# A change to a kernel

A Trainium2 kernel in Tile. Each change is traced through the code before it is run; then its result is given, and at the end why.

## The inputs

The reference program's inputs, by name, type and shape:

~~~text
x: float32 [4, 1024, 256]
ctx_1024: float32 [4, 77, 256]
itok_BxS2_4_31999: int32 [4, 77]
ctxb_2048x64: float32 [4, 77, 64]
mask_1x1xSxS2_if1: int32 [1, 1, 1024, 77]
mask_BxSxS2_bk0: bool [4, 1024, 77]
L0_xattn_A: float32 [64, 64]
L0_xattn_Bmat: float32 [256, 64]
L0_xattn_Cmat: float32 [64, 256]
L0_xattn_W_in: float32 [256, 256]
L0_xattn_b_in: float32 [256]
L0_xattn_W_qkv: float32 [768, 256]
L0_xattn_b_qkv: float32 [768]
L0_xattn_W_o: float32 [256, 256]
L0_xattn_b_o: float32 [256]
L0_xattn_W_prog: float32 [256, 64]
L0_xattn_b_prog: float32 [256]
L0_xattn_g1: float32 [256]
L0_xattn_beta1: float32 [256]
L0_xattn_g2: float32 [256]
L0_xattn_beta2: float32 [256]
L1_xattn_ln_g: float32 [256]
L1_xattn_ln_b: float32 [256]
L1_xattn_wq: float32 [256, 1024]
L1_xattn_bq: float32 [1024]
L1_xattn_wkv: float32 [256, 2048]
L1_xattn_bkv: float32 [2048]
L1_xattn_wo: float32 [1024, 256]
L1_xattn_bo: float32 [256]
L2_xattn_Wq: float32 [256, 256]
L2_xattn_bq: float32 [256]
L2_xattn_Wk: float32 [256, 256]
L2_xattn_bk: float32 [256]
L2_xattn_Wv: float32 [256, 256]
L2_xattn_bv: float32 [256]
L2_xattn_Wo: float32 [256, 256]
L2_xattn_bo: float32 [256]
L2_xattn_ln_g: float32 [256]
L2_xattn_ln_b: float32 [256]
L3_xattn_qn_w: float32 [256]
L3_xattn_qn_b: float32 [256]
L3_xattn_cn_w: float32 [256]
L3_xattn_cn_b: float32 [256]
L3_xattn_n2_w: float32 [256]
L3_xattn_n2_b: float32 [256]
L3_xattn_q_w: float32 [256, 256]
L3_xattn_kv_w: float32 [256, 512]
L3_xattn_proj_w: float32 [256, 256]
L3_xattn_proj_b: float32 [256]
L3_xattn_fc1_w: float32 [256, 1024]
L3_xattn_fc1_b: float32 [1024]
L3_xattn_fc2_w: float32 [1024, 256]
L3_xattn_fc2_b: float32 [256]
~~~

## The kernel

This version passes the check below.

~~~python
from contextlib import ExitStack
import concourse.bass as bass
import concourse.tile as tile
from concourse import mybir
from concourse.masks import make_identity
from concourse._compat import with_exitstack
F32 = mybir.dt.float32
FR = mybir.dt.float32r
BF = mybir.dt.bfloat16
I32 = mybir.dt.int32
U8 = mybir.dt.uint8
AF = mybir.ActivationFunctionType
ALU = mybir.AluOpType
AX = mybir.AxisListType
PSUM = bass.MemoryType.PSUM
DRAM = bass.MemoryType.DRAM
NB, T, D, NK = 4, 1024, 256, 77
EPS = 1e-5
SL = 16
SC = T // SL
SW = (SC + 1) * 2
ROUNDS = 6
NEG = -3.38e38
NT = 2
TB = NT * 128
WA, LA, WB, LB = 6, 2, 4, 10
NX, NE = 6, 4
NCH = 5
ROWS = [128, 128, 128, 128, 104]
def pieces(lo, hi):
    return list(range(lo // 128, (hi - 1) // 128 + 1))
def rounds_of(groups):
    out = []
    for i in range(max(len(g) for g in groups)):
        for j, g in enumerate(groups):
            if i < len(g):
                out.append((j, g[i], i == 0, i == len(g) - 1))
    return out
@with_exitstack
def body(ctx: ExitStack, tc: tile.TileContext, w, out, stop_after=None):
    nc = tc.nc
    pe, dve, act, pool, sp = nc.tensor, nc.vector, nc.scalar, nc.gpsimd, nc.sync
    def mk(p, shape, dt=F32, name="t", **kw):
        if name in SMALL and id(p) in BUFS:
            kw["bufs"] = 8
        elif "bufs" not in kw and name in BUFS.get(id(p), {}):
            kw["bufs"] = BUFS[id(p)][name]
        return p.tile(shape, dt, name=name, tag=kw.pop("tag", name), **kw)
    BUFS = {}
    SMALL = ("lnst", "lnmv", "lnrs", "rs_v", "rs_t", "rs_i", "mx", "sm", "r")
    psS = ctx.enter_context(tc.tile_pool(name="psS", bufs=2, space=PSUM))
    psT = ctx.enter_context(tc.tile_pool(name="psT", bufs=2, space=PSUM))
    psM = ctx.enter_context(tc.tile_pool(name="psM", bufs=2, space=PSUM))
    dr = ctx.enter_context(tc.tile_pool(name="dr", bufs=1, space=DRAM))
    cst = ctx.enter_context(tc.tile_pool(name="cst", bufs=1))
    rctx = ExitStack()
    scn = rctx.enter_context(tc.tile_pool(name="scn", bufs=1, side="right"))
    def bank():
        return psM.tile([128, 512], F32, name="pm", tag="pm")
    def tbank():
        return psT.tile([128, 512], F32, name="pt", tag="pt")
    def row(p, name):
        t = mk(p, [128, w[name].shape[0]], name="r_" + name)
        sp.dma_start(out=t, in_=w[name].partition_broadcast(128))
        return t
    def col(p, ap, n, name):
        t = mk(p, [128, n], name="c_" + name)
        sp.dma_start(out=t, in_=ap.rearrange("(c p) -> p c", p=128))
        return t
    def load_w(p, ap, name):
        c = ap.shape[0] // 128
        t = mk(p, [128, c, ap.shape[1]], name=name)
        sp.dma_start(out=t, in_=ap.rearrange("(c p) n -> p c n", p=128))
        return t
    def split(dst_hi, dst_lo, src):
        act.copy(dst_hi, src)
        dve.tensor_tensor(dst_lo, src, dst_hi, ALU.subtract)
    ident = mk(cst, [128, 128], name="ident")
    make_identity(nc, ident)
    identb = mk(cst, [128, 128], BF, name="identb")
    dve.tensor_copy(identb, ident)
    m8 = mk(cst, [128, 8], name="m8")
    dve.tensor_reduce(m8, ident.rearrange("p (h d) -> p h d", d=16), AX.X, ALU.add)
    m4 = mk(cst, [128, 4], name="m4")
    dve.tensor_reduce(m4, ident.rearrange("p (h d) -> p h d", d=32), AX.X, ALU.add)
    ones = mk(cst, [128, 128], name="ones")
    dve.memset(ones, 1.0)
    hm = mk(cst, [128, NCH, 8], name="hm")
    dve.memset(hm, 1.0)
    pool.affine_select(hm, hm, pattern=[[128, NCH], [-NK, 8]], base=0,
                       channel_multiplier=1, compare_op=ALU.is_ge, fill=0.0)
    pool.affine_select(hm, hm, pattern=[[-128, NCH], [NK, 8]], base=NK - 1,
                       channel_multiplier=-1, compare_op=ALU.is_ge, fill=0.0)
    causal = mk(cst, [128, NK], BF, name="causal")
    dve.memset(causal, 0.0)
    pool.affine_select(causal, causal, pattern=[[-1, NK]], base=0,
                       channel_multiplier=1, compare_op=ALU.is_ge, fill=NEG)
    def transpose_w(src, nchunk, dst, scale_col=None, k=1.0):
        for kc in range(2):
            for o in range(0, nchunk, 4):
                n = min(4, nchunk - o)
                ps = bank()
                for i in range(n):
                    pe.transpose(ps[:, i * 128:(i + 1) * 128],
                                 src[:, o + i, kc * 128:(kc + 1) * 128], ident)
                d = dst[:, kc, o * 128:(o + n) * 128]
                if scale_col is None and k == 1.0:
                    act.copy(d, ps[:, :n * 128])
                elif scale_col is None:
                    dve.tensor_scalar(d, ps[:, :n * 128], k, None, ALU.mult)
                else:
                    dve.tensor_scalar(d, ps[:, :n * 128], scale_col[:, kc:kc + 1], k,
                                      ALU.mult, ALU.mult)
    def col_times_w(wt, vec, n, out_t, k=1.0, add=None):
        ps = bank()
        for m in range(n):
            for kc in range(2):
                pe.matmul(ps[:, m:m + 1], lhsT=wt[:, kc, m * 128:(m + 1) * 128],
                          rhs=vec[:, kc:kc + 1], start=kc == 0, stop=kc == 1)
        if add is None:
            dve.tensor_scalar(out_t, ps[:, :n], k, None, ALU.mult)
        else:
            dve.tensor_tensor(out_t, ps[:, :n], add, ALU.add)
            if k != 1.0:
                dve.tensor_scalar(out_t, out_t, k, None, ALU.mult)
    def split_w(p, src, name):
        h = mk(p, list(src.shape), FR, name=name + "h")
        l = mk(p, list(src.shape), FR, name=name + "l")
        split(h, l, src)
        return h, l
    def mm3(o, a, b, start, stop):
        pe.matmul(o, lhsT=a[0], rhs=b[0], start=start, stop=False)
        pe.matmul(o, lhsT=a[0], rhs=b[1], start=False, stop=False)
        pe.matmul(o, lhsT=a[1], rhs=b[0], start=False, stop=stop)
    def rsqrt(p, y, var, n, rows):
        v = mk(p, [128, n], name="rs_v")[:rows]
        t = mk(p, [128, n], name="rs_t")[:rows]
        i = mk(p, [128, n], I32, name="rs_i")[:rows]
        dve.tensor_scalar(v, var, EPS, None, ALU.add)
        dve.tensor_scalar(i, v.bitcast(I32), 1, None, ALU.logical_shift_right)
        dve.tensor_scalar(y.bitcast(I32), i, -1.0, float(0x5F3759DF), ALU.mult, ALU.add)
        dve.tensor_scalar(v, v, -0.5, None, ALU.mult)
        for _ in range(3):
            dve.tensor_tensor(t, y, y, ALU.mult)
            dve.tensor_tensor(t, t, v, ALU.mult)
            dve.scalar_tensor_tensor(y, t, 1.5, y, ALU.add, ALU.mult)
    def ln_hat(p, src, n, rows=128, eng=None, name="xh"):
        st = mk(p, [128, n, 6], name="lnst")
        mv = mk(p, [128, n, 2], name="lnmv")
        rs = mk(p, [128, n], name="lnrs")
        xh = mk(p, [128, n, D], name=name)
        for i in range(n):
            dve.bn_stats(st[:rows, i], src[:rows, i])
            dve.bn_aggr(mv[:rows, i], st[:rows, i])
        rsqrt(p, rs[:rows], mv[:rows, :, 1], n, rows)
        for i in range(n):
            (eng or dve).tensor_scalar(xh[:rows, i], src[:rows, i], mv[:rows, i, 0:1],
                                       rs[:rows, i:i + 1], ALU.subtract, ALU.mult)
        return xh
    def to_T(xh):
        ps = bank()
        for kc in range(2):
            for i in range(NT):
                o = kc * TB + i * 128
                pe.transpose(ps[:, o:o + 128], xh[:, i, kc * 128:(kc + 1) * 128], ident)
        return ps.rearrange("p (c t) -> p c t", c=2)
    def to_T_split(p, xh, one=False):
        h = mk(p, [128, 2, TB], FR, name="xTh")
        l = mk(p, [128, 2, TB], FR, name="xTl")
        ps = to_T(xh)
        if one:
            act.activation(h, ps, AF.Identity, bias=ones[:, 0:1])
            dve.scalar_tensor_tensor(l, ps, 1.0, h, ALU.add, ALU.subtract)
        else:
            split(h, l, ps)
        return h, l
    def q_proj(p, wq, bq, xT):
        qh = mk(p, [128, 2, TB], FR, name="qTh")
        ql = mk(p, [128, 2, TB], FR, name="qTl")
        ps = bank().rearrange("p (m t) -> p m t", m=2)
        for m in range(2):
            sl = slice(m * 128, (m + 1) * 128)
            for kc in range(2):
                mm3(ps[:, m], (wq[0][:, kc, sl], wq[1][:, kc, sl]),
                    (xT[0][:, kc], xT[1][:, kc]), kc == 0, kc == 1)
        for m in range(2):
            act.activation(qh[:, m], ps[:, m], AF.Identity, bias=bq[:, m:m + 1])
            dve.scalar_tensor_tensor(ql[:, m], ps[:, m], bq[:, m:m + 1], qh[:, m], ALU.add, ALU.subtract)
        return qh, ql
    def stile():
        return psS.tile([128, 2, 512], F32, name="S", tag="S")
    def softmax_a(p, S, mult=None):
        sv = S[:, :, :308].rearrange("p j (h k) -> p j h k", k=NK)
        mx = mk(p, [128, 2, 4], name="mx")
        dve.tensor_reduce(mx, sv, AX.X, ALU.max)
        P = mk(p, [128, 8 * NK], name="P")
        pv = P.rearrange("p (j h k) -> p j h k", j=2, k=NK)
        dve.tensor_tensor(pv, sv, mx[:, :, :, None].broadcast_to([128, 2, 4, NK]), ALU.subtract)
        act.activation(P, P, AF.Exp)
        p8 = P.rearrange("p (h k) -> p h k", k=NK)
        if mult is not None:
            pool.tensor_tensor(p8, p8, mult[:, None, :].broadcast_to([128, 8, NK]), ALU.mult)
        return P
    def softmax_b(p, P, eps=None):
        p8 = P.rearrange("p (h k) -> p h k", k=NK)
        sm = mk(p, [128, 8], name="sm")
        dve.tensor_reduce(sm, p8, AX.X, ALU.add)
        if eps is not None:
            dve.tensor_scalar(sm, sm, eps, None, ALU.add)
        r = mk(p, [128, 8], name="r")
        dve.reciprocal(r, sm)
        pool.tensor_tensor(p8, p8, r[:, :, None].broadcast_to([128, 8, NK]), ALU.mult)
    def units(p, n, scores, done, eps=None, mult=None):
        P = {}
        for u in range(n + 2):
            if u >= 2:
                done(u - 2, P.pop(u - 2))
            if u < n:
                S = stile()
                scores(u, S)
                P[u] = softmax_a(p, S, mult(u) if mult else None)
            if 1 <= u <= n:
                softmax_b(p, P[u - 1], eps)
            if u < n + 1:
                yield
    def evac_T(eT, P, ti):
        for c0, n in ((0, 3), (3, 2)):
            tp = tbank()
            for c in range(c0, c0 + n):
                r = ROWS[c]
                pe.transpose(tp[:r, (c - c0) * 128:(c - c0) * 128 + 128], P[:, c * 128:c * 128 + r], ident)
            v = tp.rearrange("p (c t) -> p c t", t=128)
            if n == 3:
                act.copy(eT[:, c0:c0 + 3, ti * 128:(ti + 1) * 128], v[:, :3])
            else:
                act.copy(eT[:, 3, ti * 128:(ti + 1) * 128], v[:, 0])
                act.copy(eT[:104, 4, ti * 128:(ti + 1) * 128], v[:104, 1])
    def pv(ps, V, eT, off, groups):
        for g, c, st, en in rounds_of(groups):
            r = ROWS[c]
            o = off + g * 32
            pe.matmul(ps[32 * g:32 * g + 32, :], lhsT=V[:r, c, o:o + 32], rhs=eT[:r, c, :],
                      start=st, stop=en, tile_position=(0, 32 * g))
    def tokmm(ps, lhs, rhs, n):
        for t in range(NT):
            for c in range(n):
                pe.matmul(ps[:, t], lhsT=lhs(c, t), rhs=rhs(c), start=c == 0, stop=c == n - 1)
    def out_proj(oT, wo, xb, dst):
        ps = bank().rearrange("p (t d) -> p t d", d=D)
        tokmm(ps, lambda c, t: oT[:, c, t * 128:(t + 1) * 128], lambda c: wo[:, c], 2)
        dve.tensor_tensor(dst, ps, xb, ALU.add)
    def rowb(r):
        return r[:, None, :].broadcast_to([128, NT, D])
    def add_row(p, src, r, name="xb"):
        t = mk(p, [128, NT, D], name=name)
        pool.tensor_tensor(t, src, rowb(r), ALU.add)
        return t
    def toks(ap, b, i):
        return ap[b, i * TB:(i + 1) * TB].rearrange("(i p) d -> p i d", p=128)
    def drive(gens, width, lag):
        gens, live, n = list(gens), [], 0
        while gens or live:
            if gens and len(live) < width and n >= lag:
                live.append(gens.pop(0))
                n = 0
            n += 1
            for g in list(live):
                if next(g, 1) is not None:
                    live.remove(g)
            if not live:
                n = lag
    xcr = mk(scn, [128, 2, NB, NK], name="xcr")
    xch = mk(scn, [128, 2, NB, NK], name="xch")
    with tc.tile_pool(name="ctxp", bufs=2, side="right") as cp:
        for b in range(NB):
            ct = mk(cp, [128, 1, D], name="ct")
            sp.dma_start(out=ct[:NK, 0], in_=w["ctx_1024"][b])
            ch = ln_hat(cp, ct, 1, rows=NK, name="ch")
            ps = bank()
            for i, s in enumerate((ct, ch)):
                for kc in range(2):
                    o = (2 * i + kc) * 128
                    pe.transpose(ps[:, o:o + NK], s[:NK, 0, kc * 128:(kc + 1) * 128], ident[:NK, :NK])
            v = ps.rearrange("p (i c k) -> p i c k", i=2, k=128)
            act.copy(xcr[:, :, b], v[:, 0, :, :NK])
            dve.tensor_copy(xch[:, :, b], v[:, 1, :, :NK])
    def ctx_affine(p, g, b_):
        t = mk(p, [128, 2, NB, NK], name="cn")
        for kc in range(2):
            dve.tensor_scalar(t[:, kc], xch[:, kc], g[:, kc:kc + 1], b_[:, kc:kc + 1], ALU.mult, ALU.add)
        return t
    def k_blockdiag(p, cn, wk, bk, nh, mask, emit):
        pss = []
        for m in range(2):
            ps = bank()
            for kc in range(2):
                pe.matmul(ps[:, :NB * NK], lhsT=wk[:, kc, m * 128:(m + 1) * 128],
                          rhs=cn[:, kc].rearrange("p b k -> p (b k)"), start=kc == 0, stop=kc == 1)
            pss.append(ps)
        for b in range(NB):
            kf = mk(p, [128, 2, nh, NK], name="kf")
            for m in range(2):
                src = pss[m][:, b * NK:(b + 1) * NK][:, None, :].broadcast_to([128, nh, NK])
                mb = mask[:, :, None].broadcast_to([128, nh, NK])
                if bk is None:
                    dve.tensor_tensor(kf[:, m], src, mb, ALU.mult)
                else:
                    dve.scalar_tensor_tensor(kf[:, m], src, bk[:, m:m + 1], mb, ALU.add, ALU.mult)
            emit(b, kf.rearrange("p m h k -> p m (h k)"))
    def v_packed(p, cn, wv, voff, brow, dh, emit):
        nh = D // dh
        for b in range(NB):
            per = mk(p, [128, 2, 3, NK], name="per")
            pool.tensor_copy(per, cn[:, :, b][:, :, None, :].broadcast_to([128, 2, 3, NK]))
            pf = per.rearrange("p c r k -> p c (r k)")
            vp = mk(p, [128, NCH, D], name="vp")
            for c in range(NCH):
                o = (128 * c) % NK
                ps = bank()
                for kc in range(2):
                    pe.matmul(ps[:, :D], lhsT=pf[:, kc, o:o + 128], rhs=wv[:, kc, voff:voff + D],
                              start=kc == 0, stop=kc == 1)
                src = ps[:, :D]
                if brow is not None:
                    dve.tensor_tensor(vp[:, c], src, brow, ALU.add)
                    src = vp[:, c]
                g = nh // 8
                dve.tensor_tensor(vp[:, c].rearrange("p (g h d) -> p g h d", g=g, h=8),
                                  src.rearrange("p (g h d) -> p g h d", g=g, h=8),
                                  hm[:, c][:, None, :, None].broadcast_to([128, g, 8, dh]), ALU.mult)
            emit(b, vp)
    x1m_d = dr.tile([NB, T, D], F32, name="x1m_d")
    s_d = dr.tile([NB, 64, T], F32, name="s_d")
    Ut = mk(scn, [128, SL, SW], name="Ut")
    Z = mk(scn, [128, SL, SW], name="Z")
    AT = mk(cst, [128, 128], name="AT")
    A2 = mk(cst, [128, 128], name="A2")
    dve.memset(A2, 0.0)
    sp.dma_start(out=A2[0:64, 0:64], in_=w["L0_xattn_A"])
    sp.dma_start(out=A2[64:128, 64:128], in_=w["L0_xattn_A"])
    ps = bank()
    pe.transpose(ps[:, :128], A2, ident)
    act.copy(AT, ps[:, :128])
    dve.memset(Ut[:, SL - 1, 0:2], 0.0)
    dve.memset(Z[:, SL - 1, :], 0.0)
    with tc.tile_pool(name="wA", bufs=1, side="right") as wa, tc.tile_pool(name="bA", bufs=1, side="right") as ba:
        g1 = col(wa, w["L0_xattn_g1"], 2, "g1")
        be1 = col(wa, w["L0_xattn_beta1"], 2, "be1")
        g2 = col(wa, w["L0_xattn_g2"], 2, "g2")
        be2 = col(wa, w["L0_xattn_beta2"], 2, "be2")
        bqkv = col(wa, w["L0_xattn_b_qkv"], 6, "bqkv")
        bin_c = col(wa, w["L0_xattn_b_in"], 2, "bin")
        KA, VA = [None] * NB, [None] * NB
        woT = mk(wa, [128, 2, D], name="woT")
        wqT = mk(wa, [128, 2, D], name="wqT")
        bq = mk(wa, [128, 2], name="bq")
        wu = mk(wa, [128, 2, 64], name="wu")
        bu = mk(wa, [128, 1], name="bu")
        bo = row(wa, "L0_xattn_b_o")
        modr = mk(wa, [128, NB, D], name="modr")
        sc = 32 ** -0.5
        with tc.tile_pool(name="pA", bufs=1, side="right") as pa, tc.tile_pool(name="pA2", bufs=2, side="right") as pa2:
            wqkv = load_w(pa, w["L0_xattn_W_qkv"], "wqkv")
            wo = load_w(pa, w["L0_xattn_W_o"], "wo")
            win = load_w(pa, w["L0_xattn_W_in"], "win")
            bmat = load_w(pa, w["L0_xattn_Bmat"], "bmat")
            wprog = load_w(pa, w["L0_xattn_W_prog"], "wprog")
            wT = mk(pa, [128, 2, 768], name="wT")
            transpose_w(wqkv, 6, wT)
            transpose_w(wo, 2, woT)
            for kc in range(2):
                dve.tensor_scalar(wqT[:, kc], wT[:, kc, 0:D], g1[:, kc:kc + 1], sc, ALU.mult, ALU.mult)
            col_times_w(wT, be1, 2, bq, k=sc, add=bqkv[:, 0:2])
            wqA = split_w(wa, wqT, "wqA")
            vb = mk(pa, [128, 2, 128], name="vb")
            dve.tensor_copy(vb, bqkv[:, 4:6, None].broadcast_to([128, 2, 128]))
            ps = bank()
            for kc in range(2):
                pe.matmul(ps[:, :D], lhsT=vb[:, kc], rhs=woT[:, kc], start=kc == 0, stop=kc == 1)
            dve.tensor_tensor(bo, ps[:, :D], bo, ALU.add)
            bu_ps = bank()
            wu_raw = mk(pa, [128, 2, 64], name="wu_raw")
            ps = bank()
            for m in range(2):
                for kc in range(2):
                    pe.matmul(ps[:, m * 64:(m + 1) * 64], lhsT=win[:, kc, m * 128:(m + 1) * 128],
                              rhs=bmat[:, kc], start=kc == 0, stop=kc == 1)
            act.copy(wu_raw, ps[:, :128].rearrange("p (m s) -> p m s", s=64))
            for kc in range(2):
                dve.tensor_scalar(wu[:, kc], wu_raw[:, kc], g2[:, kc:kc + 1], None, ALU.mult)
            for q in (slice(0, 64), slice(64, 128)):
                for kc in range(2):
                    pe.matmul(bu_ps[q, 0:1], lhsT=bmat[:, kc], rhs=bin_c[:, kc:kc + 1], start=kc == 0, stop=False)
                for kc in range(2):
                    pe.matmul(bu_ps[q, 0:1], lhsT=wu_raw[:, kc], rhs=be2[:, kc:kc + 1], start=False, stop=kc == 1)
            act.copy(bu, bu_ps[:, 0:1])
            wpT = mk(pa, [64, D], name="wpT")
            ps = bank()
            for kc in range(2):
                pe.transpose(ps[:64, kc * 128:(kc + 1) * 128], wprog[:, kc], ident)
            act.copy(wpT, ps[:64, :D])
            bprog = row(pa, "L0_xattn_b_prog")
            for b in range(NB):
                cb = mk(pa2, [NK, 64], name="cb")
                sp.dma_start(out=cb, in_=w["ctxb_2048x64"][b])
                ps = bank()
                pe.matmul(ps[:64, 0:1], lhsT=cb, rhs=ones[:NK, 0:1], start=True, stop=True)
                pm = mk(pa2, [64, 128], name="pm_")
                dve.tensor_scalar(pm, ps[:64, 0:1].broadcast_to([64, 128]), 1.0 / NK, None, ALU.mult)
                ps = bank()
                pe.matmul(ps[:, :D], lhsT=pm, rhs=wpT, start=True, stop=True)
                dve.tensor_tensor(modr[:, b], ps[:, :D], bprog, ALU.add)
            cn0 = ctx_affine(pa, g1, be1)
            def emitK0(b, kf):
                h = mk(ba, [128, 2, 4 * NK], FR, name=f"KAh{b}")
                l = mk(ba, [128, 2, 4 * NK], FR, name=f"KAl{b}")
                split(h, l, kf)
                KA[b] = (h, l)
            def emitV0(b, vp):
                VA[b] = vp
            k_blockdiag(pa2, cn0, wT[:, :, D:2 * D], bqkv[:, 2:4], 4, m4, emitK0)
            v_pool = ba
            for b in range(NB):
                pass
            class _P:
                def __init__(self):
                    self.i = 0
                def tile(self, shape, dt, name, tag, **kw):
                    if tag == "vp":
                        self.i += 1
                        return ba.tile(shape, dt, name=f"vpA{self.i}", tag=f"vpA{self.i}")
                    return pa2.tile(shape, dt, name=name, tag=tag, **kw)
            v_packed(_P(), cn0, wT, 2 * D, None, 32, emitV0)
        with tc.tile_pool(name="kA", bufs=2, side="right") as k2:
            BUFS[id(k2)] = dict(xb=6, xh=4, xTh=3, xTl=3, qTh=3, qTl=3, P=6, x1=4, x2T=3, x1m=3, oT=3)
            def stream0(b, i):
                x4 = mk(k2, [128, NT, D], name="x4", bufs=6)
                sp.dma_start(out=x4, in_=toks(w["x"], b, i))
                xb = add_row(k2, x4, bo)
                xh = ln_hat(k2, x4, NT)
                yield
                xT = to_T_split(k2, xh)
                yield
                qT = q_proj(k2, wqA, bq, xT)
                yield
                eT = mk(k2, [128, NCH, TB], name="eT", bufs=3)
                def scores(u, S):
                    tk = slice(u * 128, (u + 1) * 128)
                    for j in range(2):
                        mm3(S[:, j, :308], (qT[0][:, j, tk], qT[1][:, j, tk]),
                            (KA[b][0][:, j], KA[b][1][:, j]), True, True)
                yield from units(k2, NT, scores, lambda u, P: evac_T(eT, P, u))
                yield
                oT = mk(k2, [128, 2, TB], name="oT")
                ps = bank().rearrange("p (u t) -> p u t", u=2)
                for u in range(2):
                    pv(ps[:, u], VA[b], eT, u * 128,
                       [pieces(NK * (4 * u + h), NK * (4 * u + h) + NK) for h in range(4)])
                act.copy(oT, ps)
                yield
                x1 = mk(k2, [128, NT, D], name="x1", bufs=3)
                out_proj(oT, woT, xb, x1)
                xh2 = ln_hat(k2, x1, NT)
                yield
                x2T = mk(k2, [128, 2, TB], name="x2T")
                act.copy(x2T, to_T(xh2))
                x1m = mk(k2, [128, NT, D], name="x1m")
                pool.tensor_tensor(x1m, x1, rowb(modr[:, b]), ALU.add)
                sp.dma_start(out=toks(x1m_d, b, i), in_=x1m)
                yield
                ph = slice(64 * (b // 2), 64 * (b // 2) + 64)
                ps = bank()
                for kc in range(2):
                    pe.matmul(ps[ph, :TB], lhsT=wu[:, kc], rhs=x2T[:, kc], start=kc == 0, stop=kc == 1)
                nch = TB // SL
                uv = Ut.rearrange("p j (c b) -> p b c j", b=2)[ph, b % 2, 1 + i * nch:1 + (i + 1) * nch, :]
                dve.tensor_scalar(uv, ps[ph, :TB].rearrange("p (c j) -> p c j", j=SL), bu[ph, 0:1], None, ALU.add)
            drive([stream0(b, i) for b in range(NB) for i in range(T // TB)], WA, LA)
    dG = dr.tile([NB, 128, 2, 2, 16 * NK], F32, name="dG")
    dVW = dr.tile([NB, 128, 10, D], F32, name="dVW")
    dK = [dr.tile([NB, 128, 2, 2, 8 * NK], F32, name=f"dK{l}") for l in (2, 3)]
    dV = [dr.tile([NB, 128, NCH, D], F32, name=f"dV{l}") for l in (2, 3)]
    csb = ctx.enter_context(tc.tile_pool(name="csb", bufs=1))
    wq2 = [mk(csb, [128, 2, D], FR, name=f"wq2{s}") for s in "hl"]
    wq3 = [mk(csb, [128, 2, D], FR, name=f"wq3{s}") for s in "hl"]
    f1 = [mk(csb, [128, 2, 1024], FR, name=f"f1{s}") for s in "hl"]
    wo2 = mk(csb, [128, 2, D], name="wo2")
    wo3 = load_w(csb, w["L3_xattn_proj_w"], "wo3")
    f2 = load_w(csb, w["L3_xattn_fc2_w"], "f2")
    bq2 = mk(csb, [128, 2], name="bq2")
    bq3 = mk(csb, [128, 2], name="bq3")
    bf1 = mk(csb, [128, 8], name="bf1")
    cmat = mk(csb, [64, D], name="cmat")
    sp.dma_start(out=cmat, in_=w["L0_xattn_Cmat"])
    bo1 = row(csb, "L1_xattn_bo")
    bo2 = row(csb, "L2_xattn_bo")
    g2r = row(csb, "L2_xattn_ln_g")
    b2r = row(csb, "L2_xattn_ln_b")
    bo3 = row(csb, "L3_xattn_proj_b")
    bf2 = row(csb, "L3_xattn_fc2_b")
    m2b = mk(csb, [128, 8, NK], BF, name="m2b")
    m2f = mk(csb, [128, 8, NK], name="m2f")
    def scan_round():
        for j in range(SL):
            ps = bank()
            pe.matmul(ps[:, :2 * SC], lhsT=AT, rhs=(Ut[:, SL - 1, 0:2 * SC] if j == 0 else Ut[:, j - 1, 2:SW]),
                      start=True, stop=False)
            pe.matmul(ps[:, :2 * SC], lhsT=AT, rhs=(Z[:, SL - 1, 0:2 * SC] if j == 0 else Z[:, j - 1, 2:SW]),
                      start=False, stop=True)
            act.activation(Z[:, j, 2:SW], ps[:, :2 * SC], AF.Silu)
    Sv = mk(scn, [128, (SC - 1) * 2], name="Sv")
    for r in range(ROUNDS):
        if r == ROUNDS - 1:
            dve.tensor_copy(Sv, Z[:, SL - 1, 2:2 * SC])
        scan_round()
    with tc.tile_pool(name="pB", bufs=1, side="right") as pb, tc.tile_pool(name="pB2", bufs=2, side="right") as pb2:
        mi = mk(pb, [128, 8, NK], I32, name="mi")
        sp.dma_start(out=mi, in_=w["mask_1x1xSxS2_if1"][0, 0].rearrange("(i p) k -> p i k", p=128))
        dve.tensor_copy(m2f, mi)
        dve.tensor_scalar(m2b, m2f, 0.0, -1e9, ALU.is_equal, ALU.mult)
        w2 = {}
        for n in ("Wq", "Wk", "Wv", "Wo"):
            t = mk(pb2, [128, 2, D], name="w2raw")
            sp.dma_start(out=t, in_=w["L2_xattn_" + n].rearrange("(c p) n -> p c n", p=128))
            w2[n] = wo2 if n == "Wo" else mk(pb, [128, 2, D], name="w2" + n)
            transpose_w(t, 2, w2[n], k=0.25 if n == "Wq" else 1.0)
        split(wq2[0], wq2[1], w2["Wq"])
        bqr = col(pb, w["L2_xattn_bq"], 2, "bq2r")
        dve.tensor_scalar(bq2, bqr, 0.25, None, ALU.mult)
        bk2 = col(pb, w["L2_xattn_bk"], 2, "bk2")
        bv2 = row(pb, "L2_xattn_bv")
        def emitK(l):
            def f(b, kf):
                h = mk(pb2, [128, 2, 2, 8 * NK], FR, name="kst")
                split(h[:, 0], h[:, 1], kf)
                sp.dma_start(out=dK[l][b], in_=h.bitcast(F32))
            return f
        def emitV(l):
            def f(b, vp):
                sp.dma_start(out=dV[l][b], in_=vp)
            return f
        k_blockdiag(pb2, xcr, w2["Wk"], bk2, 8, m8, emitK(0))
        v_packed(pb2, xcr, w2["Wv"], 0, bv2, 16, emitV(0))
        qn_w = col(pb, w["L3_xattn_qn_w"], 2, "qnw")
        qn_b = col(pb, w["L3_xattn_qn_b"], 2, "qnb")
        n2_w = col(pb, w["L3_xattn_n2_w"], 2, "n2w")
        n2_b = col(pb, w["L3_xattn_n2_b"], 2, "n2b")
        cnw = col(pb, w["L3_xattn_cn_w"], 2, "cnw")
        cnb = col(pb, w["L3_xattn_cn_b"], 2, "cnb")
        qw = load_w(pb, w["L3_xattn_q_w"], "qw")
        col_times_w(qw, qn_b, 2, bq3, k=0.25)
        for kc in range(2):
            dve.tensor_scalar(qw[:, kc], qw[:, kc], qn_w[:, kc:kc + 1], 0.25, ALU.mult, ALU.mult)
        split(wq3[0], wq3[1], qw)
        fw = load_w(pb, w["L3_xattn_fc1_w"], "fw")
        fb = col(pb, w["L3_xattn_fc1_b"], 8, "fb")
        col_times_w(fw, n2_b, 8, bf1, add=fb)
        for kc in range(2):
            dve.tensor_scalar(fw[:, kc], fw[:, kc], n2_w[:, kc:kc + 1], None, ALU.mult)
        split(f1[0], f1[1], fw)
        kvw = load_w(pb, w["L3_xattn_kv_w"], "kvw")
        cn3 = ctx_affine(pb2, cnw, cnb)
        k_blockdiag(pb2, cn3, kvw[:, :, 0:D], None, 8, m8, emitK(1))
        v_packed(pb2, cn3, kvw, D, None, 16, emitV(1))
    with tc.tile_pool(name="pC", bufs=1, side="right") as pb, tc.tile_pool(name="pC2", bufs=2, side="right") as pb2:
        lg = col(pb, w["L1_xattn_ln_g"], 2, "lg")
        lb = col(pb, w["L1_xattn_ln_b"], 2, "lb")
        lgr = row(pb, "L1_xattn_ln_g")
        lbr = row(pb, "L1_xattn_ln_b")
        dve.tensor_tensor(lbr, lbr, lgr, ALU.subtract)
        cn1 = ctx_affine(pb2, lg, lb)
        bqc = col(pb, w["L1_xattn_bq"], 8, "bq1")
        bkv = col(pb, w["L1_xattn_bkv"], 16, "bkv1")
        wq1 = load_w(pb, w["L1_xattn_wq"], "wq1")
        wq1T = mk(pb, [128, 8, D], name="wq1T")
        wtl = mk(pb, [128, 8], name="wtl")
        for m in range(8):
            ps = bank()
            for kc in range(2):
                pe.transpose(ps[:, kc * 128:(kc + 1) * 128], wq1[:, kc, m * 128:(m + 1) * 128], ident)
            tmp = mk(pb2, [128, D], name="wtmp")
            dve.tensor_tensor(tmp, ps[:, :D], lbr, ALU.mult)
            dve.tensor_reduce(wtl[:, m:m + 1], tmp, AX.X, ALU.add)
            dve.tensor_tensor(wq1T[:, m], ps[:, :D], lgr, ALU.mult)
        dve.tensor_tensor(wtl, wtl, bqc, ALU.add)
        dve.tensor_scalar(wtl, wtl, 1.0 / D, None, ALU.mult)
        for m in range(8):
            dve.tensor_scalar(wq1T[:, m], wq1T[:, m], wtl[:, m:m + 1], 0.125, ALU.add, ALU.mult)
        wkv = load_w(pb, w["L1_xattn_wkv"], "wkv")
        wo1 = load_w(pb, w["L1_xattn_wo"], "wo1")
        KT = mk(pb, [128, 8, NB, NK], name="KT")
        VT = mk(pb, [128, 8, NB, NK], name="VT")
        for m in range(16):
            ps = bank()
            for kc in range(2):
                pe.matmul(ps[:, :NB * NK], lhsT=wkv[:, kc, m * 128:(m + 1) * 128],
                          rhs=cn1[:, kc].rearrange("p b k -> p (b k)"), start=kc == 0, stop=kc == 1)
            d = (KT if m < 8 else VT)[:, m % 8].rearrange("p b k -> p (b k)")
            dve.tensor_scalar(d, ps[:, :NB * NK], bkv[:, m:m + 1], None, ALU.add)
        Kbd = mk(pb, [128, 8, 2, NK], name="Kbd")
        VS = 282
        Vbd = mk(pb, [128, 128 + 8 * VS], name="Vbd")
        dve.memset(Kbd, 0.0)
        dve.memset(Vbd, 0.0)
        Vv = Vbd[:, 128:].rearrange("p (m s) -> p m s", s=VS)
        for b in range(NB):
            for q in range(2):
                sl = slice(64 * q, 64 * q + 64)
                dve.tensor_copy(Kbd[sl, :, q, :], KT[sl, :, b, :])
                pool.tensor_copy(Vv[sl, :, q * NK:(q + 1) * NK], VT[sl, :, b, :])
            for kc in range(2):
                gst = mk(pb2, [128, 2, 16 * NK], FR, name="gst")
                for p0, n in ((0, 3), (3, 3), (6, 2)):
                    ps = bank()
                    for m in range(p0, p0 + n):
                        pe.matmul(ps[:, (m - p0) * 154:(m - p0 + 1) * 154],
                                  lhsT=wq1T[:, m, kc * 128:(kc + 1) * 128],
                                  rhs=Kbd[:, m].rearrange("p q k -> p (q k)"), start=True, stop=True)
                    split(gst[:, 0, p0 * 154:(p0 + n) * 154], gst[:, 1, p0 * 154:(p0 + n) * 154], ps[:, :n * 154])
                sp.dma_start(out=dG[b][:, :, kc], in_=gst.bitcast(F32))
            for u in range(2):
                vst = mk(pb2, [128, NCH, D], name="vst")
                for c in range(NCH):
                    ms = [m for m in range(4) if 154 * m < 128 * c + 128 and 154 * m + 154 > 128 * c]
                    ps = bank()
                    for i, m in enumerate(ms):
                        mm = 4 * u + m
                        o = 128 + mm * VS + 128 * c - 154 * m
                        pe.matmul(ps[:, :D], lhsT=Vbd[:, o:o + 128], rhs=wo1[:, mm],
                                  start=i == 0, stop=i == len(ms) - 1)
                    act.copy(vst[:, c], ps[:, :D])
                sp.dma_start(out=dVW[b][:, u * NCH:(u + 1) * NCH], in_=vst)
    ne = mk(scn, [128, (SC - 1) * 2], name="ne")
    nm = mk(scn, [128, 1], name="nm")
    fi = mk(scn, [1, 1], I32, name="fi")
    dve.tensor_tensor(ne, Sv, Z[:, SL - 1, 2:2 * SC], ALU.not_equal)
    dve.tensor_reduce(nm, ne, AX.X, ALU.max)
    ps = bank()
    pe.matmul(ps[:1, 0:1], lhsT=nm, rhs=ones[:, 0:1], start=True, stop=True)
    dve.tensor_copy(fi, ps[:1, 0:1])
    with tc.tile_critical():
        rv = nc.values_load(fi[0:1, 0:1], min_val=0, max_val=128)
    with tc.If(rv > 0):
        with tc.For_i(0, SC - ROUNDS, 1):
            scan_round()
    with tc.tile_pool(name="sout", bufs=1, side="right") as so:
        Sf = mk(so, [128, 2, T], name="Sf")
        zv = Z.rearrange("p j (c b) -> p b c j", b=2)
        uv = Ut.rearrange("p j (c b) -> p b c j", b=2)
        for b2 in range(2):
            dve.tensor_tensor(Sf[:, b2].rearrange("p (c j) -> p c j", j=SL), zv[:, b2, 1:, :], uv[:, b2, 1:, :],
                              ALU.add)
            for ph in range(2):
                sp.dma_start(out=s_d[2 * ph + b2], in_=Sf[64 * ph:64 * ph + 64, b2])
    rctx.close()
    with tc.tile_pool(name="bt", bufs=1) as bt, tc.tile_pool(name="kB", bufs=2) as k2:
        BUFS[id(k2)] = dict(x=5, xb=4, xh=2, xTh=4, xTl=4, P=6)
        batch = {}
        def load_batch(b):
            G = mk(bt, [128, 2, 2, 16 * NK], FR, name="G")
            sp.dma_start(out=G.bitcast(F32), in_=dG[b])
            VW = mk(bt, [128, 10, D], name="VW")
            sp.dma_start(out=VW, in_=dVW[b])
            m3u = mk(bt, [128, 8, NK], U8, name="m3u")
            sp.dma_start(out=m3u, in_=w["mask_BxSxS2_bk0"][b].rearrange("(i p) k -> p i k", p=128))
            m3b = mk(bt, [128, 8, NK], BF, name="m3b")
            dve.tensor_scalar(m3b, m3u, NEG, None, ALU.mult)
            batch[b] = dict(G=G, VW=VW, m3b=m3b)
        def load_kv(b, l):
            kt = mk(bt, [128, 2, 2, 8 * NK], FR, name=f"K{l}")
            sp.dma_start(out=kt.bitcast(F32), in_=dK[l][b])
            vt = mk(bt, [128, NCH, D], name=f"V{l}")
            sp.dma_start(out=vt, in_=dV[l][b])
            batch[b][l] = (kt, vt)
        def xt(name="x"):
            return mk(k2, [128, NT, D], name=name)
        def stream(b, i):
            if i == 0:
                load_batch(b)
            bt_ = batch[b]
            xin = xt()
            sp.dma_start(out=xin, in_=toks(x1m_d, b, i))
            st = mk(k2, [64, TB], name="st")
            sp.dma_start(out=st, in_=s_d[b][:, i * TB:(i + 1) * TB])
            yield
            x = xt()
            ps = bank().rearrange("p (t d) -> p t d", d=D)
            tokmm(ps, lambda c, t: st[:, t * 128:(t + 1) * 128], lambda c: cmat, 1)
            dve.tensor_tensor(x, ps, xin, ALU.add)
            yield
            xb = add_row(k2, x, bo1)
            xh = ln_hat(k2, x, NT)
            yield
            xT = to_T_split(k2, xh, one=True)
            yield
            if i == 0:
                load_kv(b, 0)
            G, VW = bt_["G"], bt_["VW"]
            x2 = xt()
            eTs = {}
            def scores(n, S):
                ti, u = n // 2, n % 2
                if u == 0:
                    eTs[ti] = mk(k2, [128, 10, 128], name="eT", bufs=NE)
                tk = slice(ti * 128, (ti + 1) * 128)
                for j in range(2):
                    so = S[:, j, :308]
                    cz = i == 0 and ti == 0
                    if cz:
                        pe.matmul(so, lhsT=identb, rhs=causal[:, None, :].broadcast_to([128, 4, NK]),
                                  start=True, stop=False)
                    gs = slice(u * 616 + j * 308, u * 616 + (j + 1) * 308)
                    for kc in range(2):
                        mm3(so, (xT[0][:, kc, tk], xT[1][:, kc, tk]),
                            (G[:, 0, kc, gs], G[:, 1, kc, gs]), not cz and kc == 0, kc == 1)
            def done(n, P):
                u = n % 2
                evac_T(eTs[n // 2][:, u * NCH:(u + 1) * NCH], P, 0)
            yield from units(k2, 2 * NT, scores, done)
            yield
            po = bank().rearrange("p (t d) -> p t d", d=D)
            for t in range(NT):
                for c in range(10):
                    r = ROWS[c % NCH]
                    pe.matmul(po[:, t], lhsT=eTs[t][:r, c], rhs=VW[:r, c], start=c == 0, stop=c == 9)
                yield
            dve.tensor_tensor(x2, po, xb, ALU.add)
            x = x2
            for l in range(2):
                if l == 0:
                    yield
                    xT = to_T_split(k2, x)
                    yield
                    qT = q_proj(k2, wq2, bq2, xT)
                    mb, wo_, bo_ = m2b, wo2, bo2
                else:
                    xh = ln_hat(k2, x, NT)
                    yield
                    xT = to_T_split(k2, xh)
                    yield
                    qT = q_proj(k2, wq3, bq3, xT)
                    mb, wo_, bo_ = bt_["m3b"], wo3, bo3
                xb = add_row(k2, x, bo_)
                yield
                if i == 0 and l == 0:
                    load_kv(b, 1)
                oT = mk(k2, [128, 2, TB], name="oT")
                pso = None
                K, V = bt_[l]
                eTu = {}
                def scores2(n, S):
                    u, ti = n // NT, n % NT
                    if ti == 0:
                        eTu[u] = mk(k2, [128, NCH, TB], name="eT", bufs=NE)
                    gi = i * NT + ti
                    tk = slice(ti * 128, (ti + 1) * 128)
                    for j in range(2):
                        so = S[:, j, :308]
                        pe.matmul(so, lhsT=identb, rhs=mb[:, gi][:, None, :].broadcast_to([128, 4, NK]),
                                  start=True, stop=False)
                        ks = slice(j * 308, (j + 1) * 308)
                        mm3(so, (qT[0][:, u, tk], qT[1][:, u, tk]),
                            (K[:, 0, u, ks], K[:, 1, u, ks]), False, True)
                def done2(n, P):
                    u, ti = n // NT, n % NT
                    evac_T(eTu[u], P, ti)
                    if ti == NT - 1 and u == 0:
                        later.append(u)
                later = []
                def pv_u(u):
                    ps = bank()
                    pv(ps[:, :TB], V, eTu[u], u * 128, [pieces(154 * g, 154 * g + 154) for g in range(4)])
                    act.copy(oT[:, u], ps[:, :TB])
                for _ in units(k2, 2 * NT, scores2, done2, eps=1e-9 if l == 0 else None,
                               mult=(lambda n: m2f[:, i * NT + n % NT]) if l == 0 else None):
                    yield
                    if later:
                        pv_u(later.pop())
                yield
                pv_u(1)
                yield
                xn = xt()
                out_proj(oT, wo_, xb, xn)
                if l == 0:
                    xh = ln_hat(k2, xn, NT)
                    x = xt()
                    pool.tensor_tensor(x, xh, rowb(g2r), ALU.mult)
                    pool.tensor_tensor(x, x, rowb(b2r), ALU.add)
                else:
                    x = xn
                yield
            xb = add_row(k2, x, bf2)
            xh = ln_hat(k2, x, NT)
            yield
            xT = to_T_split(k2, xh)
            yield
            y = xt()
            h = mk(k2, [128, 8, TB], name="h", bufs=1)
            for j0 in range(0, 8, 2):
                ps = bank().rearrange("p (m t) -> p m t", m=2)
                for j in range(j0, j0 + 2):
                    js = slice(j * 128, (j + 1) * 128)
                    for kc in range(2):
                        mm3(ps[:, j - j0], (f1[0][:, kc, js], f1[1][:, kc, js]),
                            (xT[0][:, kc], xT[1][:, kc]), kc == 0, kc == 1)
                    act.activation(h[:, j], ps[:, j - j0], AF.Gelu, bias=bf1[:, j:j + 1])
                yield
            po = bank().rearrange("p (t d) -> p t d", d=D)
            for t in range(NT):
                for j in range(8):
                    pe.matmul(po[:, t], lhsT=h[:, j, t * 128:(t + 1) * 128], rhs=f2[:, j],
                              start=j == 0, stop=j == 7)
                yield
            dve.tensor_tensor(y, po, xb, ALU.add)
            sp.dma_start(out=toks(out, b, i), in_=y)
        drive([stream(b, i) for b in range(NB) for i in range(T // TB)], WB, LB)
_INS = ["x", "ctx_1024", "ctxb_2048x64", "mask_1x1xSxS2_if1", "mask_BxSxS2_bk0",
        "L0_xattn_A", "L0_xattn_Bmat", "L0_xattn_Cmat", "L0_xattn_W_in", "L0_xattn_b_in", "L0_xattn_W_qkv",
        "L0_xattn_b_qkv", "L0_xattn_W_o", "L0_xattn_b_o", "L0_xattn_W_prog", "L0_xattn_b_prog", "L0_xattn_g1",
        "L0_xattn_beta1", "L0_xattn_g2", "L0_xattn_beta2",
        "L1_xattn_ln_g", "L1_xattn_ln_b", "L1_xattn_wq", "L1_xattn_bq", "L1_xattn_wkv", "L1_xattn_bkv",
        "L1_xattn_wo", "L1_xattn_bo",
        "L2_xattn_Wq", "L2_xattn_bq", "L2_xattn_Wk", "L2_xattn_bk", "L2_xattn_Wv", "L2_xattn_bv", "L2_xattn_Wo",
        "L2_xattn_bo", "L2_xattn_ln_g", "L2_xattn_ln_b",
        "L3_xattn_qn_w", "L3_xattn_qn_b", "L3_xattn_cn_w", "L3_xattn_cn_b", "L3_xattn_n2_w", "L3_xattn_n2_b",
        "L3_xattn_q_w", "L3_xattn_kv_w", "L3_xattn_proj_w", "L3_xattn_proj_b", "L3_xattn_fc1_w",
        "L3_xattn_fc1_b", "L3_xattn_fc2_w", "L3_xattn_fc2_b"]
def kernel(**inputs):
    import numpy as np
    import concourse.bacc as bacc
    from concourse.bass_utils import run_bass_kernel_spmd
    nc = bacc.Bacc("TRN2", target_bir_lowering=False, num_devices=1)
    arrays, w = {}, {}
    for name in _INS:
        a = np.ascontiguousarray(inputs[name])
        arrays[f"in_{name}"] = a
        w[name] = nc.dram_tensor(f"in_{name}", a.shape, mybir.dt.from_np(a.dtype), kind="ExternalInput").ap()
    out = nc.dram_tensor("out_0", (NB, T, D), F32, kind="ExternalOutput").ap()
    with tile.TileContext(nc) as tc:
        body(tc, w, out)
    r = run_bass_kernel_spmd(nc, [arrays], core_ids=[0])
    return r.results[0]["out_0"]
~~~

## The check

Each version is built for the chip and then run in the instruction-level simulator with its race detector on. The run must end, and the outputs must be finite and agree with the reference within bounds. A version can fail by a data race, a semaphore race, a deadlock, NaN or inf, wrong values, a read of memory that it has not written, or a refusal by the build. The simulator fills memory that was never written with NaN and refuses most reads of bytes that still belong to an earlier tile. Tile gives a tile its slot at its first write; tiles of one tag take their slots in the order in which the code first writes them, while other ready work may be reordered; a deadlock over slots is found when the kernel is built.

## Change 1, to the kernel above

~~~diff
--- before.py
+++ after.py
@@ -475,7 +475,8 @@
                 nch = TB // SL
                 uv = Ut.rearrange("p j (c b) -> p b c j", b=2)[ph, b % 2, 1 + i * nch:1 + (i + 1) * nch, :]
                 dve.tensor_scalar(uv, ps[ph, :TB].rearrange("p (c j) -> p c j", j=SL), bu[ph, 0:1], None, ALU.add)
-            drive([stream0(b, i) for b in range(NB) for i in range(T // TB)], WA, LA)
+            with tc.manual_schedule():
+                drive([stream0(b, i) for b in range(NB) for i in range(T // TB)], WA, LA)
     dG = dr.tile([NB, 128, 2, 2, 16 * NK], F32, name="dG")
     dVW = dr.tile([NB, 128, 10, D], F32, name="dVW")
     dK = [dr.tile([NB, 128, 2, 2, 8 * NK], F32, name=f"dK{l}") for l in (2, 3)]
@@ -813,7 +814,8 @@
                 yield
             dve.tensor_tensor(y, po, xb, ALU.add)
             sp.dma_start(out=toks(out, b, i), in_=y)
-        drive([stream(b, i) for b in range(NB) for i in range(T // TB)], WB, LB)
+        with tc.manual_schedule():
+            drive([stream(b, i) for b in range(NB) for i in range(T // TB)], WB, LB)
 _INS = ["x", "ctx_1024", "ctxb_2048x64", "mask_1x1xSxS2_if1", "mask_BxSxS2_bk0",
         "L0_xattn_A", "L0_xattn_Bmat", "L0_xattn_Cmat", "L0_xattn_W_in", "L0_xattn_b_in", "L0_xattn_W_qkv",
         "L0_xattn_b_qkv", "L0_xattn_W_o", "L0_xattn_b_o", "L0_xattn_W_prog", "L0_xattn_b_prog", "L0_xattn_g1",
~~~

### Trace

1. The diff, hunk by hunk.
- Hunk 1: wraps the first `drive(...)` (`stream0`, `WA, LA = 6, 2`) in `with tc.manual_schedule():`. It covers, among others, the k2 tags `x4, xb, xh, xTh, xTl, qTh, qTl, P, eT, oT, x1, x2T, x1m`, PSUM pools psS, psT, psM, and `Ut`.
- Hunk 2: wraps the second `drive(...)` (`stream`, `WB, LB = 4, 10`) in the same way. It covers the `bt` tags with `bufs=1` (`G, VW, m3u, m3b, K0, V0, K1, V1`), the k2 tags and the same PSUM pools.
No operand, shape, tag or index changes.

2. What the wrapper alters. By its name it takes ordering away from the scheduler, leaving each engine the order in which the code issues. Read that way, the question for each tag becomes: when a new tile is first written, do the earlier tiles in its slots already have all their readers behind them in code order?

3. First drive. `drive` starts a stream every 2 rounds, oldest stepped first. The segments of `stream0` are: 0 load, `xb`, `xh`; 1 `xT`; 2 `qT`; 3 to 6 units; 7 `oT`; 8 `x1` and a second `xh`; 9 `x2T`, `x1m`; 10 `Ut`. In round 10 streams 0 to 5 stand at 10, 8, 6, 4, 2, 0.
`xb` lives from 0 to 8. When stream 5 writes it, streams 2, 3 and 4 still hold theirs: 4 of 6 slots.
`xh` lives 0 to 1 and 8 to 9: at most 2 of 4 here. `qTh` lives 2 to 4: at most 2 of 3. `eT` lives 5 to 7: at most 2 of 3.
Each `bank()` and each S tile is consumed within its own segment. Code order suffices for hunk 1.

4. Second drive, segment count. 0 `load_batch`, `xin`, `st`; 1 `x`; 2 `xh`; 3 `xT`; 4 to 9 units over G; 10 and 11 VW; 12 `x2`; 13 `xT`; 14 `qT`; 15 to 20 units (l=0); 21 `pv_u(1)`; 22 `out_proj`; 23 `ln_hat`; 24 `xT`; 25 `qT`; 26 to 31 units (l=1); 32 and 33; then the MLP to 42. That is 43 segments.
Starts, counted from the first stream: 0, 10, 20, 30. Stream 4 is refused at 40 because `len(live) < width` fails with four live. Stream 0 ends in round 42, so stream 4, which is (b=1, i=0), starts in round 43.

5. Is `m3b` free in round 43? Its tag has one slot, through `mk(bt, ...)` with `bufs=1`. The writer is `dve.tensor_scalar(m3b, m3u, NEG, None, ALU.mult)` in segment 0 of stream 4. The readers are the matmuls with `rhs=mb[:, gi]...` in segments 26 to 29, where `mb` is `bt_["m3b"]`.
In round 43 streams 1, 2, 3 stand at 33, 23, 13. Stream 1 is past its readers. Streams 2 and 3 belong to batch 0 and have not issued theirs; those come in rounds 46 and 56 at the earliest. So batch 1's `m3b` is first written, in code order, before the last readers of batch 0's.

6. Can it wait without harm? The DVE write needs the slot, hence stream 3's mask matmuls. Before these, stream 3 needs DVE work issued after round 43: softmax in segments 15 to 20, `ln_hat` in 23, the `dve.tensor_tensor(dst_lo, ...)` of its split in 24, and `ql` in 25. With code order kept, these stand behind the `m3b` write on VectorE. The write waits for the matmul and the matmul for DVE work behind the write: a closed cycle. With the default scheduler, the other ready DVE work may go first.

7. Other `bt` tags. G is last read in segment 7 and VW in 11; stream 3 is at 13, so both are free. `K0` is written in round 47 (stream 4, segment 4), while stream 3 still reads `K0` in segment 18 (round 48) and `V0` in 21: again an allocation ahead of the release in code order, though the DMA is on SP. The `m3b` case comes earlier.

8. Forecast. Hunk 1 should hold. Hunk 2 meets a one-slot tag rewritten while two older streams still owe reads; with code order kept, the cycle is certain at the first batch change and independent of timing. It should appear as a slot deadlock when the kernel is built. The remaining doubt is whether the wrapper really fixes the order.

Verdict before the run: it deadlocks (chance of passing: 10 in 100).

### Result

The version deadlocked.

~~~text
DeadlockException: Deadlock detected!
Tile K0_7082 (needed by I-7083, InstDMACopy from kernel.py::672) is waiting for a slot of tag 'K0' (without tag= or offset=, a tile's tag is its name) of pool 'bt' (bufs=1); all of that tag's slots are held by K0_4829.
Tile m3b_6809 (needed by I-6810, InstTensorScalarPtr from kernel.py::668) is waiting for a slot of tag 'm3b' (without tag= or offset=, a tile's tag is its name) of pool 'bt' (bufs=1); all of that tag's slots are held by m3b_4781.
Tile pm_6874 (needed by I-6875, InstMatmult from kernel.py::247) is waiting for a slot of tag 'pm' (without tag= or offset=, a tile's tag is its name) of pool 'psM' (bufs=2); all of that tag's slots are held by pm_6845, pm_6854.
If the tiles on a line above must be live at the same time, raise bufs= for their tag or give some of them another tag.
  line 841, in kernel: with tile.TileContext(nc) as tc:
~~~

## Trying a fix

Steps 5 and 6 found this: m3b_6809 is the `dve.tensor_scalar(m3b, m3u, NEG, None, ALU.mult)` of line 668, waiting for m3b_4781. The wait on pm follows from blocked VectorE; K0's needs only PE work ahead. The m3b write must come after stream 3's readers; a second slot would cost space.

~~~diff
--- before.py
+++ after.py
@@ -665,7 +665,5 @@
             m3u = mk(bt, [128, 8, NK], U8, name="m3u")
             sp.dma_start(out=m3u, in_=w["mask_BxSxS2_bk0"][b].rearrange("(i p) k -> p i k", p=128))
-            m3b = mk(bt, [128, 8, NK], BF, name="m3b")
-            dve.tensor_scalar(m3b, m3u, NEG, None, ALU.mult)
-            batch[b] = dict(G=G, VW=VW, m3b=m3b)
+            batch[b] = dict(G=G, VW=VW, m3u=m3u)
         def load_kv(b, l):
             kt = mk(bt, [128, 2, 2, 8 * NK], FR, name=f"K{l}")
@@ -741,4 +739,7 @@
                     yield
                     qT = q_proj(k2, wq3, bq3, xT)
+                    if i == 0:
+                        bt_["m3b"] = mk(bt, [128, 8, NK], BF, name="m3b")
+                        dve.tensor_scalar(bt_["m3b"], bt_["m3u"], NEG, None, ALU.mult)
                     mb, wo_, bo_ = bt_["m3b"], wo3, bo3
                 xb = add_row(k2, x, bo_)
~~~

Stream 4 now writes `m3b` in its segment 25, round 68, after stream 3's last mask matmul in round 59. `m3u` lives longer, but its next load comes in round 86. No space is added. `K0`, `V0`, `K1` and `V1` still wait on SP, each for matmuls that need no later DMA. The counts of `x`, `eT` and `pm` seem to suffice; a miscount there is the main risk. Chance of passing: 80 in 100.

The patched version passed the check.

The run confirms that writing `m3b` in segment 25 removes the cycle at the batch changes, and that the `K0` wait closes no cycle by itself. The try's words "K0's needs only PE work ahead" are false for the failed version: stream 3's `K0` matmuls also need DVE work behind the `m3b` write, such as `ql` of its segment 14 in round 44 and the softmax reads that free the S slots. The `K0` wait in the message is therefore a consequence of the blocked VectorE, as the wait on `pm` is. The patch cures the fault with both wrappers kept; the patched version was not run on a chip. It gives up the early conversion of the mask. The loads of `K0`, `V0`, `K1` and `V1` still hold up SP behind older readers, a place to mend. Hunk 1 is in the passing version unchanged; it was not run without hunk 2.

## Why change 1 failed

The rule: where issue order is fixed, a first write that reuses a slot must come after the last reader of the slot's old tile, or at least those readers must need nothing, directly or through other engines, that is queued behind the write on its engine. It rests on the message, which names the one slot of `m3b` as held by the older tile, and on the code order that `manual_schedule` keeps on VectorE. Before the change the scheduler was free to put other ready DVE work first.

On a chip. The build stops while the instructions are being ordered, so no program exists and nothing reaches a chip.

The trace in hindsight. Steps 5 and 6 decided it. One detail in step 6 is false: "softmax in segments 15 to 20". `softmax_a` runs in 15 to 18 and `softmax_b` in 16 to 19; segment 20 only runs `evac_T`, with no DVE work. Recounted, the 43 segments, the starts 0, 10, 20, 30 and 43, and rounds 46, 47, 48 and 56 hold. Step 2 rested on a guess from the wrapper's name; the result bears it out as far as the cycle goes. Step 7's `K0` case is in the message too, but the patched version leaves that load where it was and passes: the load waits on SP, and stream 3's readers need no DMA behind it.

To carry over. When a change fixes the issue order of interleaved streams, check for each tag whether a first write that needs a used slot comes, in code order, after the last reader of the tile in that slot, in whichever stream that reader is, and count the rounds to see it. Tags with one slot are the first to look at. Where it does not, check whether those readers need, directly or through other engines, work queued behind the write on its engine.
